# A change to a kernel

A Trainium2 kernel in raw Bass. Each change is traced through the code before it is run; then its result is given, and at the end why.

## The inputs

The reference program's inputs, by name, type and shape:

~~~text
x: float32 [32, 64, 256]
ctx_1024: float32 [32, 1601, 256]
L0_xattn_Wq: float32 [256, 256]
L0_xattn_bq: float32 [256]
L0_xattn_Wk: float32 [256, 256]
L0_xattn_bk: float32 [256]
L0_xattn_Wv: float32 [256, 256]
L0_xattn_bv: float32 [256]
L0_xattn_gamma: float32 [256]
L0_xattn_beta: float32 [256]
L0_attn_w_kv: float32 [256, 512]
L0_attn_w_q: float32 [128, 256]
L0_attn_b_q: float32 [128]
L0_attn_w_out: float32 [256, 256]
L0_attn_b_out: float32 [256]
L0_ffn_router_w: float32 [16, 256]
L0_ffn_router_bias: float32 [16]
L0_ffn_up_proj: float32 [16, 256, 128]
L0_ffn_gate_proj: float32 [16, 256, 128]
L0_ffn_down_proj: float32 [16, 128, 256]
L0_ffn_sh_gate: float32 [256, 256]
L0_ffn_sh_up: float32 [256, 256]
L0_ffn_sh_down: float32 [256, 256]
~~~

## The kernel

This version passes the check below. Parts that the changes do not touch are left out, as marked.

~~~python
from contextlib import ExitStack
import concourse.bass as bass
from concourse import mybir
def perceiver_layer(nc, t, out):
    fp32 = mybir.dt.float32
    i32 = mybir.dt.int32
    u32 = mybir.dt.uint32
    ALU = mybir.AluOpType
    ACT = mybir.ActivationFunctionType
    AX = mybir.AxisListType
    x_in, ctx_in = t["x"], t["ctx_1024"]
    NL, NB, D = x_in.shape
    KEYS = ctx_in.shape[1]
    P = 128
    DH = D // P
    TOK = NL * NB
    PAIRS = TOK // P
    KT = KEYS // P
    TAIL = KEYS - KT * P
    KB = -(-KEYS // 512)
    KW = [min(512, KEYS - 512 * kb) for kb in range(KB)]
    LN_EPS = 1e-5
    TG = 2 * (2 * (KB - 1) + 1)
    TGH = TG // 2
    PH = KB // 2
    PV_LATE = 6
    RING = 3
    QD = t["L0_attn_w_q"].shape[0]
    HEADS = 16
    HD = QD // HEADS
    DV = D // HEADS
    NP = NL // 2 + 1
    Q_SCALE = float(DV) ** -0.5
    NG = TOK // P
    GB = P // NL
    CHUNKS = (4, 5, 5, 2)
    ROWS = 4
    KV_RING = 4
    HG = 6
    GROUPS = [(h, min(HG, HEADS - h)) for h in range(0, HEADS, HG)]
    NE, _, HID = t["L0_ffn_up_proj"].shape
    TOPK = 2
    NK = NG * TOPK
    SLOTS = (TOPK * TOK + NE * (P - 1)) // P
    NOWHERE = TOPK * TOK
    ROW = D + 1
    cross = ExitStack()
    with cross:
        def sb(name, shape, dt=fp32):
            return cross.enter_context(nc.sbuf_tensor(name, shape, dt))
        def sem(name):
            return cross.enter_context(nc.semaphore(name))
        bank = [cross.enter_context(nc.psum_tensor(f"bank{n}", [P, 512], fp32)) for n in range(8)]
        mid = nc.dram_tensor("mid", [TOK, 2 * D], fp32).ap()
        rows_dram = nc.dram_tensor("rows_by_expert", [SLOTS * P, ROW], fp32).ap()
        y_dram = nc.dram_tensor("expert_out", [TOPK * TOK, D], fp32).ap()
# ... lines 57 to 118 left out
        UT = sb("UT", [P, DH, P])
# ... lines 120 to 181 left out
        S = bank[0:KB]
        T = bank[4:6]
        U = bank[6]
        M = bank[7]
# ... lines 186 to 290 left out
        before_done = sem("before_done")
        gap_ready = sem("gap_ready")
        gap_exp = sem("gap_exp")
        gap_sum_ready = sem("gap_sum_ready")
        mix_ready = sem("mix_ready")
        tiles_step = sem("tiles_step")
        first_ready = sem("first_ready")
        place_step = sem("place_step")
        place_ready = sem("place_ready")
        expert_step = sem("expert_step")
        dest_ready = sem("dest_ready")
        scattered = sem("scattered")
        shared_up_done = sem("shared_up_done")
        shared_silu = sem("shared_silu")
        shared_hid_ready = sem("shared_hid_ready")
        shared_done = sem("shared_done")
        shared_added = sem("shared_added")
        rowT_done = sem("rowT_done")
        rowT_copied = sem("rowT_copied")
        dest_copied = sem("dest_copied")
        gu_done = sem("gu_done")
        silu_done = sem("silu_done")
        hid_ready = sem("hid_ready")
        hidT_done = sem("hidT_done")
        hidT_copied = sem("hidT_copied")
        down_done = sem("down_done")
        y_ready = sem("y_ready")
        mixed_ready = sem("mixed_ready")
        out_ready = sem("out_ready")
        written = sem("written")
        kv_loaded = [sem(f"kv_loaded{r}") for r in range(KV_RING)]
        row_loaded = [sem(f"row_loaded{r}") for r in range(ROWS)]
        y_sent = [sem(f"y_sent{r}") for r in range(ROWS)]
        y_loaded = [sem(f"y_loaded{n}") for n in range(len(CHUNKS))]
        block = cross.enter_context(nc.Block())
        TGROUPS = [(kb, b, dh) for kb in range(KB - 1) for b in range(2) for dh in range(DH)] \
            + [(KB - 1, b, None) for b in range(2)]
        USES = [("T", n) for n in range(6)] + [("P", 0), ("T", 6), ("T", 7), ("P", 1)] \
            + [("T", n) for n in range(8, 12)] + [("P", 2), ("T", 12), ("T", 13), ("P", 3)]
        LATE_QUERIES = {1: (2, 0), 3: (2, 1), 5: (3, 0), 10: (3, 1)}
        def count_of(use, i):
            kind, n = USES[use]
            mine = sum(1 for m in range(use % 2, use + 1, 2) if USES[m][0] == kind)
            if kind == "T":
                return (t_dve if use % 2 else t_act), i * TGH + mine
            return (probT_dve if use % 2 else probT_act), (i - 1) * PH + mine
        def done_of(use, i):
            kind, n = USES[use]
            return (t_done, i * TG + (n + 1)) if kind == "T" else (probT_done, (i - 1) * KB + (n + 1))
        def copy_of(use):
            (kind, n), of = USES[use], T[use % 2]
            if kind == "P":
                rows, tiles = (P, 4) if n < KB - 1 else (TAIL, 1)
                return probT[0:rows, 4 * n:4 * n + tiles, :].rearrange("p a b -> p (a b)"), of[0:rows, 0:tiles * P]
            kb, b, dh = TGROUPS[n]
            if dh is None:
                return (ctxT[:, b, :, KT * P:KEYS],
                        of[:, 0:DH * P].rearrange("p (d k) -> p d k", d=DH)[:, :, 0:TAIL])
            return ctxT[:, b, dh, kb * 512:(kb + 1) * 512], of[:, :]
        @block.sync
        def _(sp):
            rows = x_in.rearrange("l b c -> (l b) c").rearrange("(i p) c -> p i c", p=P)
            for to, of in ((wq, "L0_xattn_Wq"), (wk, "L0_xattn_Wk")):
                sp.dma_start(to[:, :, :], t[of].rearrange("(k p) f -> p k f", p=P)).then_inc(qk_loaded, 16)
            for n in range(4):
                sp.dma_start(x_all[:, 4 * n:4 * n + 4, :], rows[:, 4 * n:4 * n + 4, :]).then_inc(x_loaded[n], 16)
            def load(i, r):
                pair = ctx_in[bass.ds(2 * i, 2)]
                sp.dma_start(ring[:, r, :, 0:KT, :].rearrange("p b k c -> p b (k c)"),
                             pair[:, 0:KT * P, :].rearrange("b (p k) c -> p b (k c)", k=KT)).then_inc(ctx_loaded[r], 16)
                sp.dma_start(ring[0:TAIL, r, :, KT, :],
                             pair[:, KT * P:KEYS, :].rearrange("b p c -> p b c")).then_inc(ctx_loaded[r], 16)
            def store(k):
                sp.wait_ge(n1_ready, k + 1)
                cols = mid.rearrange("(g q l) c -> l q g c", g=16, q=4)
                for b in range(2):
                    sp.dma_start(cols[bass.ds(2 * k + b, 1)].squeeze(0),
                                 stage[64 * b:64 * b + 64, :, :].rearrange("p a c -> p (a c)")).then_inc(stored, 16)
            sp.sem_inc(stored, 32)
# ... lines 370 to 394 left out
            def load_group(g, r):
                rows = mid[bass.ds(g * P, P)]
                sp.dma_start(kv_in[:, r, :], rows[:, D:2 * D]).then_inc(kv_loaded[r], 16)
                sp.dma_start(x1_all[:, bass.ds(g, 1), :].squeeze(1), rows[:, 0:D]).then_inc(kv_loaded[r], 16)
            def load_expert(e):
                for a, of in enumerate(("gate", "up")):
                    sp.dma_start(w_gu[:, bass.ds(e, 1), :, a * HID:(a + 1) * HID].squeeze(1),
                                 t[f"L0_ffn_{of}_proj"][bass.ds(e, 1)].squeeze(0).rearrange("(k p) h -> p k h", p=P))\
                        .then_inc(experts_loaded, 16)
                sp.dma_start(w_down[:, bass.ds(e, 1), :].squeeze(1), t["L0_ffn_down_proj"][bass.ds(e, 1)].squeeze(0))\
                    .then_inc(experts_loaded, 16)
            BLANKED = SLOTS // (NG - KV_RING)
            def blank_tiles(s, n):
                sp.dma_start(rows_dram[bass.ds(s * P, n * P)].rearrange("(s p) c -> p s c", p=P),
                             blank[:, :].unsqueeze(1).broadcast_to([P, n, ROW])).then_inc(blanked, 16)
# ... lines 410 to 422 left out
            def load_rows(s, r):
                sp.dma_start(row_in[:, r, :], rows_dram[bass.ds(s * P, P), :]).then_inc(row_loaded[r], 16)
# ... lines 425 to 453 left out
        def _(pool):
# ... lines 455 to 488 left out
            for n in range(4):
                part = slice(4 * n, 4 * n + 4)
                pool.wait_ge(x_mv_ready, 4 * n + 4)
                pool.tensor_scalar(x_var[:, part], x_mv[:, part, 1], LN_EPS, None, ALU.add).then_inc(x_var_ready, 1)
                pool.wait_ge(x_var_ready, n + 1)
                pool.tensor_tensor(x_rstd[:, part], x_var[:, part], m_half[:, part], ALU.pow).then_inc(x_rstd_ready, 1)
            def take_q(i, first=False):
                pool.wait_ge(qT_copied, 2 if first else 8)
                pool.tensor_copy(q_now[:, :, :], qT_all[:, :, bass.ds(i * P, P)]).then_inc(q_now_ready, 1)
            def deviation(k, n):
                pool.wait_ge(mv_ready, 2 * k + (n + 1))
                pool.tensor_tensor(var[:, n:n + 1], mv[:, n, 1:2], eps[:, :], ALU.add).then_inc(var_ready, 1)
                pool.wait_ge(var_ready, 2 * k + (n + 1))
                pool.tensor_tensor(rstd[:, n:n + 1], var[:, n:n + 1], m_half[:, 0:1], ALU.pow).then_inc(rstd_ready, 1)
# ... lines 503 to 524 left out
            def keys_by_head(g):
                pool.wait_ge(k2_copied, g + 1)
                pool.tensor_tensor(k_blk, k_T.unsqueeze(2).broadcast_to([P, GB, HEADS, NP]),
                                   k_mask[:, :].unsqueeze(1).unsqueeze(3).broadcast_to([P, GB, HEADS, NP]),
                                   ALU.mult).then_inc(k_blk_ready, 1)
            def deviation2(k):
                pool.wait_ge(mv2_ready, k + 1)
                pool.tensor_tensor(var[:, 0:1], mv[:, 0, 1:2], eps[:, :], ALU.add).then_inc(var2_ready, 1)
                pool.wait_ge(var2_ready, k + 1)
                pool.tensor_tensor(rstd[:, 0:1], var[:, 0:1], m_half[:, 0:1], ALU.pow).then_inc(rstd2_ready, 1)
            def copy_rows(k):
                pool.wait_ge(n2_ready, k + 1)
                pool.tensor_copy(n2_second[:, bass.ds(k, 1), 0:D].squeeze(1), n2_now).then_inc(n2b_ready, 1)
            def with_bias(g):
                pool.wait_ge(xnT2_done, g + 1)
                pool.tensor_tensor(x1_all[:, bass.ds(g, 1), :].squeeze(1), x1_all[:, bass.ds(g, 1), :].squeeze(1),
                                   bout_b[:, :], ALU.add).then_inc(x1b_ready, 1)
            def turn(i, ahead=True, back3=True, back4=True):
                if ahead:
                    with_bias(i)
                if back4:
                    copy_rows(i - 4)
                if ahead:
                    keys_by_head(i)
                if back3:
                    deviation2(i - 3)
            for k in range(TOPK):
                pool.iota(n2[k][:, :, D].bitcast(i32), pattern=[[P, NG]], base=k * TOK, channel_multiplier=1)\
                    .then_inc(dest_ready, 1)
            for i in range(4):
                turn(i, back3=i >= 3, back4=False)
            with pool.Fori(4, NG) as i:
                turn(i)
            for i in range(NG, NG + 4):
                turn(i, ahead=False, back3=i < NG + 3)
                if i == NG:
                    pool.wait_ge(x2_ready, NG - 3)
# ... lines 562 to 570 left out
            for g in range(NG):
                for k in range(TOPK):
                    c = g * TOPK + k
                    pool.indirect_dma_start(rows_dram, bass.IndirectOffsetOnAxis(ap=place_i[:, c:c + 1], axis=0),
                                            n2[k][:, g, :], None).then_inc(scattered, 16)
            def send(s, r):
                pool.wait_ge(y_ready, s + 1)
                pool.indirect_dma_start(y_dram, bass.IndirectOffsetOnAxis(ap=dest[:, s:s + 1], axis=0), y_sb[:, r, :], None,
                                        bounds_check=TOPK * TOK - 1, oob_is_err=False).then_inc(y_sent[r], 16)
            for n in range(SLOTS):
                send(n, n % ROWS)
        @block.scalar
        def _(act):
# ... lines 584 to 600 left out
            act.copy(bqk_col[:, :], bank[3][:, 300:300 + DH]).then_inc(wqk_copied, 1)
            act.copy(bk_row[:, :], bank[3][:, 0:D + 1]).then_inc(bk_row_copied, 1)
            act.wait_ge(wqk_copied, 2)
            def query_block(n, dc):
                act.wait_ge(qT_done, 2 * n + dc + 1)
                act.activation(qT_all[:, dc, 512 * n:512 * n + 512], bank[6 + dc][:, :], ACT.Identity,
                               bias=bqk_col[:, dc:dc + 1]).then_inc(qT_copied, 1)
            for n in range(4):
                for dh in range(DH):
                    act.wait_ge(xnT_done, n + 1)
                    act.copy(xnT[:, n % 2, dh, :], T[dh][:, :]).then_inc(xnT_copied, 1)
                if 1 <= n <= 2:
                    for dc in range(DH):
                        query_block(n - 1, dc)
            for m, to in enumerate((w_outT, sh_gateT, sh_upT, sh_downT)):
                act.wait_ge(prep_done, m + 1)
                act.copy(to[:, :, :].rearrange("p a b -> p (a b)"), bank[m][:, :]).then_inc(prep_copied, 1)
            def copy_out(i, use):
                act.wait_ge(*done_of(use, i))
                act.copy(*copy_of(use)).then_inc(count_of(use, i)[0], 1)
            def exps(i, kb):
                if kb == 0:
                    act.wait_ge(negmax_ready, i + 1)
                act.activation(prob[:, 512 * kb:512 * kb + KW[kb]], S[kb][:, 0:KW[kb]], ACT.Exp, bias=negmax[:, 0:1],
                               accum_out=sums[:, kb:kb + 1]).then_inc(exp_done, 1)
            def UT_evac(i):
                act.wait_ge(UT_done, i + 1)
                act.copy(UT[:, :, :].rearrange("p a b -> p (a b)"), M[:, 0:D]).then_inc(UT_copied, 1)
            def turn(i, ahead=True, back1=True, back2=True, also=None):
                for use in range(0, len(USES), 2):
                    if ahead if USES[use][0] == "T" else back1:
                        copy_out(i, use)
                    for after in (use, use + 1):
                        if also and after in also:
                            query_block(*also[after])
                    if back1 and 1 <= use // 2 <= KB:
                        exps(i - 1, use // 2 - 1)
                    if back2 and use == 10:
                        UT_evac(i - 2)
            turn(0, back1=False, back2=False, also=LATE_QUERIES)
            turn(1, back2=False)
            with act.Fori(2, PAIRS) as i:
                turn(i)
            turn(PAIRS, ahead=False)
            turn(PAIRS + 1, ahead=False, back1=False)
            def turn(i, p, ahead=True, back1=True, back2=True, back3=True, back4=True):
                if ahead:
                    act.wait_ge(xnT2_done, i + 1)
                    act.copy(x_nT.rearrange("p a b -> p (a b)"), bank[0][:, 0:D]).then_inc(xnT2_copied, 1)
                if back2:
                    act.wait_ge(attnT_done, i - 1)
                    act.copy(attnT[0:HG * NP].rearrange("p a b -> p (a b)"), bank[6][0:HG * NP, 0:len(GROUPS) * P])\
                        .then_inc(attnT_copied, 1)
                if ahead:
                    act.wait_ge(q2_done, i + 1)
                    act.activation(q_T[:, p, :], bank[0][:, D:D + P], ACT.Identity, bias=bq2_col[:, 0:1]).then_inc(q2_copied, 1)
                if back3:
                    act.wait_ge(oT_done, i - 2)
                    act.copy(oT.rearrange("p a b -> p (a b)"), bank[4][:, 0:D]).then_inc(oT_copied, 1)
                if back1:
                    act.wait_ge(shifted_ready, i)
                    act.activation(attn, attn, ACT.Exp).then_inc(exp2_done, 1)
                if ahead:
                    act.wait_ge(qN_done, i + 1)
                    act.copy(q_nat.rearrange("p (h d) -> p h d", h=HEADS),
                             bank[1][:, 0:QD].rearrange("p (d h) -> p h d", h=HEADS)).then_inc(qN_copied, 1)
                if back4:
                    act.wait_ge(n2T_done, i - 3)
                    for dh in range(DH):
                        act.copy(n2T[dh][:, bass.ds((i - 4) * P, P)], bank[6][:, dh * P:dh * P + P]).then_inc(n2T_copied, 1)
                    act.copy(n2_first[:, bass.ds(i - 4, 1), 0:D].squeeze(1), n2_now).then_inc(n2a_ready, 1)
            act.wait_ge(rest_loaded, 112)
            for i in range(4):
                turn(i, i % 2, True, i >= 1, i >= 2, i >= 3, False)
            with act.Fori(2, NG // 2) as it:
                for p in range(2):
                    turn(it * 2 + p, p)
            for i in range(NG, NG + 4):
                turn(i, i % 2, False, i < NG + 1, i < NG + 2, i < NG + 3)
                if i >= NG + 2:
# ... lines 681 to 691 left out
            def turn(s, p, ahead=True, back1=True):
                if ahead:
                    act.wait_ge(rowT_done, s + 1)
                    act.copy(rowT[:, p].rearrange("p a b -> p (a b)"), bank[p][:, 0:D]).then_inc(rowT_copied, 1)
                if back1:
                    act.wait_ge(gu_done, s)
                    act.activation(silu_g[:, 1 - p, :], bank[3 - p][:, 0:HID], ACT.Silu).then_inc(silu_done, 1)
            def hidden_out(k, p):
                act.wait_ge(hidT_done, k + 1)
                act.copy(hidT[:, p, :], bank[4 + p][:, 0:P]).then_inc(hidT_copied, 1)
# ... lines 702 to 711 left out
        def _(pe):
# ... lines 713 to 738 left out
            def queries_turned(n):
                pe.wait_ge(xn_ready, 4 * n + 4)
                if n >= 1:
                    pe.wait_ge(xnT_copied, 2 * n)
                for dh in range(DH):
                    for a in range(4):
                        last = pe.transpose(T[dh][:, a * P:a * P + P], xn_all[:, 4 * n + a, dh * P:dh * P + P], ident[:, :])
                last.then_inc(xnT_done, 1)
            def queries_projected(n, dc):
                pe.wait_ge(xnT_copied, 2 * n + 2)
                if n >= 1:
                    pe.wait_ge(qT_copied, 2 * n - 1 + dc)
                for k in range(DH):
                    last = pe.matmul(bank[6 + dc][:, :], wqk[:, k, dc * P:dc * P + P], xnT[:, n % 2, k, :],
                                     start=k == 0, stop=k == DH - 1)
                last.then_inc(qT_done, 1)
# ... lines 755 to 762 left out
            for m, of in enumerate((w_out, sh_gate, sh_up, sh_down)):
# ... lines 764 to 767 left out
                last.then_inc(prep_done, 1)
            def smalls_turned():
                pe.wait_ge(qT_copied, 8)
                for k in range(DH):
                    pe.transpose(M[:, k * QD:k * QD + QD], w_q[:, k * P:k * P + P], ident[:, :])
                    pe.transpose(M[:, 256 + k * NE:256 + k * NE + NE], router_w[:, k * P:k * P + P], ident[0:NE, 0:NE])
                pe.transpose(M[:, 300:300 + NP], w_kv4, ident[0:NP, 0:NP]).then_inc(prep_done, 1)
            def fill(i, r, use):
                (kind, n), to = USES[use], T[use % 2]
                if kind == "P":
                    pe.wait_ge(exp_done, (i - 1) * KB + (n + 1))
                    for a in range(4 if n < KB - 1 else 1):
                        k = 4 * n + a
                        rows = P if k < KT else TAIL
                        last = pe.transpose(to[0:rows, a * P:a * P + P], prob[:, k * P:k * P + rows], ident[:, :])
                    last.then_inc(probT_done, 1)
                    return
                kb, b, dh = TGROUPS[n]
                if dh is None:
                    for d in range(DH):
                        last = pe.transpose(to[:, d * P:d * P + TAIL], ring[0:TAIL, r, b, KT, d * P:d * P + P],
                                            ident[0:TAIL, 0:TAIL])
                else:
                    for a in range(4):
                        last = pe.transpose(to[:, a * P:a * P + P], ring[:, r, b, 4 * kb + a, dh * P:dh * P + P], ident[:, :])
                last.then_inc(t_done, 1)
            def scores(i, kb, dh):
                if dh == 0:
                    uses = [m for m, (kind, n) in enumerate(USES) if kind == "T" and TGROUPS[n][0] == kb]
                    for m in uses[-2:]:
                        pe.wait_ge(*count_of(m, i))
                    if kb == 0:
                        pe.wait_ge(q_now_ready, i + 1)
                for b in range(2):
                    last = pe.matmul(S[kb][64 * b:64 * b + 64, 0:KW[kb]], q_now[:, dh, 64 * b:64 * b + 64],
                                     ctxT[:, b, dh, 512 * kb:512 * kb + KW[kb]], start=dh == 0, stop=dh == DH - 1)
                if dh == DH - 1:
                    last.then_inc(scores_done, 1)
            def weigh(i, r, k):
                rows = P if k < KT else TAIL
                if k % 4 == 0:
                    pe.wait_ge(*count_of(USES.index(("P", k // 4)), i + 1))
                for b in range(2):
                    last = pe.matmul(U[64 * b:64 * b + 64, 0:D], probT[0:rows, k, 64 * b:64 * b + 64],
                                     ring[0:rows, r, b, k, :], start=k == 0, stop=k == KT)
                if k == KT:
                    last.then_inc(pv_done, 1)
            def flip(i):
                pe.wait_ge(Un_ready, i + 1)
                for dh in range(DH):
                    last = pe.transpose(M[:, dh * P:dh * P + P], Un[:, dh * P:dh * P + P], ident[:, :])
                last.then_inc(UT_done, 1)
            def project(i):
                pe.wait_ge(UT_copied, i + 1)
                for k in range(DH):
                    last = pe.matmul(M[:, D:2 * D], UT[:, k, :], wv[:, k, :], start=k == 0, stop=k == DH - 1)
                last.then_inc(res_done, 1)
            AFTER = {m: [("weigh2", PV_LATE + m)] for m in range(5)}
            AFTER[5] = [("weigh2", k) for k in range(PV_LATE + 5, KT + 1)]
            AFTER[7], AFTER[8] = [("scores", 0, 0)], [("scores", 0, 1)]
            AFTER[9] = [("flip",)]
            AFTER[10], AFTER[11] = [("weigh1", 0), ("weigh1", 1)], [("scores", 1, 0)]
            AFTER[12], AFTER[13] = [("scores", 1, 1), ("project",)], [("weigh1", 2)]
            AFTER[14], AFTER[15], AFTER[16] = [("weigh1", 3)], [("scores", 2, 0)], [("scores", 2, 1)]
            AFTER[17] = [("scores", 3, 0), ("scores", 3, 1)] + [("weigh1", k) for k in range(4, PV_LATE)]
            def turn(i, r, round_, ahead=True, back1=True, back2=True, before="all", also=None):
                def there(use, ahead, back1):
                    return ahead if USES[use][0] == "T" else back1
                was = {"all": (True, True), "first": (True, False), "last": (False, True), "none": (False, False)}[before]
                if ahead:
                    pe.wait_ge(ctx_loaded[r], round_ * 32 + 32)
                for use in range(len(USES)):
                    if there(use, ahead, back1):
                        earlier = [(m, i) for m in range(use - 2, -1, -2) if there(m, ahead, back1)] \
                            + [(m, i - 1) for m in range(len(USES) - 2 + use % 2, -1, -2) if there(m, *was)]
                        if earlier:
                            pe.wait_ge(*count_of(*earlier[0]))
                        fill(i, r, use)
                    if also and use in also:
                        queries_projected(*also[use])
                    for what, *args in AFTER.get(use, ()):
                        if what == "scores" and ahead:
                            scores(i, *args)
                        elif what == "weigh1" and back1:
                            if args[0] == 0 and back2:
                                pe.wait_ge(Un_ready, i - 1)
                            weigh(i - 1, (r - 1) % RING, *args)
                        elif what == "weigh2" and back2:
                            weigh(i - 2, (r - 2) % RING, *args)
                        elif what == "flip" and back2:
                            flip(i - 2)
                        elif what == "project" and back2:
                            project(i - 2)
            pe.wait_ge(xnT_copied, 8)
            pe.wait_ge(prep_copied, 4)
            turn(0, 0, 0, back1=False, back2=False, before="none", also=LATE_QUERIES)
            smalls_turned()
            pe.wait_ge(rest_loaded, 112)
            turn(1, 1, 0, back2=False, before="first")
            pe.wait_ge(smalls_ready, 2 * GB + 2)
            turn(2, 2, 0)
            with pe.Fori(0, (PAIRS - RING) // RING) as it:
                for u in range(RING):
                    turn(it * RING + (RING + u), u, it + 1)
            turn(PAIRS - 1, (PAIRS - 1) % RING, (PAIRS - 1) // RING)
            turn(PAIRS, PAIRS % RING, None, ahead=False)
            turn(PAIRS + 1, (PAIRS + 1) % RING, None, ahead=False, back1=False, before="last")
            def rows_in(i, r, round_):
                pe.wait_ge(kv_loaded[r], round_ * 32 + 32)
                for dh in range(DH):
                    last = pe.transpose(bank[0][:, dh * P:dh * P + P], kv_in[:, r, dh * P:dh * P + P], ident[:, :])
                last.then_inc(xnT2_done, 1)
            def values(i, r):
                by_head = kv_in[:, r, :].rearrange("p (v h) -> p h v", h=HEADS)
                for b in range(GB):
                    last = pe.matmul(bank[2 + b // 2][0:HG * NP, (b % 2) * D:(b % 2) * D + D],
                                     w_rep[:, b, :, :].rearrange("p h n -> p (h n)"), by_head, start=True, stop=True)
                last.then_inc(vrep_done, 1)
            def queries(i):
                pe.wait_ge(xnT2_copied, i + 1)
                for k in range(DH):
                    last = pe.matmul(bank[0][:, D:D + P], w_qT[:, k, :], x_nT[:, k, :], start=k == 0, stop=k == DH - 1)
                last.then_inc(q2_done, 1)
            def query_rows(i, p):
                pe.wait_ge(q2_copied, i + 1)
                pe.transpose(bank[1][:, 0:QD], q_T[:, p, :], ident[:, :]).then_inc(qN_done, 1)
            def keys(i):
                pe.wait_ge(qN_copied, i + 1)
                pe.matmul(bank[1][:, QD:QD + GB * NP], q_nat,
                          w_pick[:, :, :].rearrange("p b n -> p (b n)"), start=True, stop=True).then_inc(k2_done, 1)
            def group_scores(k, p):
                pe.wait_ge(k_blk_ready, k + 1)
                for b in range(GB):
                    last = pe.matmul(bank[5][NL * b:NL * b + NL, 0:HEADS * NP], q_T[:, p, NL * b:NL * b + NL],
                                     k_blk[:, b].rearrange("p h n -> p (h n)"), start=True, stop=True)
                last.then_inc(s2_done, 1)
            def attn_turned(k):
                pe.wait_ge(exp2_done, k + 1)
                flat = attn.rearrange("p h n -> p (h n)")
                for j, (h, n) in enumerate(GROUPS):
                    last = pe.transpose(bank[6][0:n * NP, j * P:j * P + P], flat[:, h * NP:(h + n) * NP], ident[:, :])
                last.then_inc(attnT_done, 1)
            def weighted(k, p):
                pe.wait_ge(attnT_copied, k + 1)
                pe.wait_ge(v_blk_ready, k * 2 + 2)
                for b in range(GB):
                    for j, (h, n) in enumerate(GROUPS):
                        last = pe.matmul(bank[7][NL * b:NL * b + NL, h * DV:(h + n) * DV], attnT[0:n * NP, j, NL * b:NL * b + NL],
                                         v_blk[p][0:n * NP, b, h:h + n, :].rearrange("p h v -> p (h v)"), start=True, stop=True)
                last.then_inc(pv2_done, 1)
            def out_turned(k):
                pe.wait_ge(o_copied, k + 1)
                for dh in range(DH):
                    last = pe.transpose(bank[4][:, dh * P:dh * P + P], o_sb[:, dh * P:dh * P + P], ident[:, :])
                last.then_inc(oT_done, 1)
            def out_product(k):
                pe.wait_ge(oT_copied, k + 1)
                for j in range(DH):
                    last = pe.matmul(bank[4][:, D:2 * D], oT[:, j, :], w_outT[:, j, :], start=j == 0, stop=j == DH - 1)
                last.then_inc(proj_done, 1)
            def normed_turned(k):
                pe.wait_ge(n2_ready, k + 1)
                for dh in range(DH):
                    last = pe.transpose(bank[6][:, dh * P:dh * P + P], n2_now[:, dh * P:dh * P + P], ident[:, :])
                last.then_inc(n2T_done, 1)
            def turn(i, r, round_, first=False, ahead=True, back1=True, back2=True, back3=True, back4=True, back5=True):
                p = r % 2
                if ahead:
                    if not first:
                        pe.wait_ge(q2_copied, i)
                    rows_in(i, r, round_)
                if back2:
                    if back5:
                        pe.wait_ge(n2T_copied, i * 2 - 8)
                    attn_turned(i - 2)
                if ahead:
                    if not first:
                        pe.wait_ge(v_blk_ready, i * 2)
                    values(i, r)
                    queries(i)
                if back1:
                    if back2:
                        pe.wait_ge(shifted_ready, i - 1)
                    group_scores(i - 1, 1 - p)
                if back3:
                    if back4:
                        pe.wait_ge(x2_ready, i - 3)
                    out_turned(i - 3)
                if back2:
                    if back3:
                        pe.wait_ge(o_copied, i - 2)
                    weighted(i - 2, p)
                if ahead:
                    if not first:
                        pe.wait_ge(k2_copied, i)
                    query_rows(i, p)
                if back4:
                    if back5:
                        pe.wait_ge(n2T_copied, i * 2 - 8)
                    normed_turned(i - 4)
                if back3:
                    out_product(i - 3)
                if ahead:
                    keys(i)
# ... lines 972 to 980 left out
            def router(blocks):
                for k in range(DH):
                    for n in blocks:
                        last = pe.matmul(bank[0][NL * n:NL * n + NL, :], router_T[:, k, :], n2T[k][:, 512 * n:512 * n + 512],
                                         start=k == 0, stop=k == DH - 1)
                last.then_inc(logitsT_done, 1)
            def router_turned(blocks, n):
                pe.wait_ge(logitsT_copied, n)
                lo, hi = NL * blocks[0], NL * blocks[-1] + NL
                for a in range(4):
                    last = pe.transpose(bank[7][:, a * P + lo:a * P + hi], logitsT[lo:hi, a * P:a * P + P], ident[lo:hi, lo:hi])
                last.then_inc(logits_done, 1)
            def shared_half(q, a, hc):
                if q >= 1:
                    pe.wait_ge(shared_hid_ready if a else shared_silu, DH * (q - 1) + hc + 1)
                w = sh_upT if a else sh_gateT
                for k in range(DH):
                    last = pe.matmul(bank[1 + DH * a + hc][:, :], w[:, k, hc * P:hc * P + P],
                                     n2T[k][:, 512 * q:512 * q + 512], start=k == 0, stop=k == DH - 1)
                last.then_inc(shared_up_done, 1)
            for i in range(NG, NG + 4):
                turn(i, i % KV_RING, None, False, False, i < NG + 1, i < NG + 2, i < NG + 3)
                if i == NG + 1:
                    router((0, 1, 2))
# ... lines 1005 to 1015 left out
            def shared_up(q):
                for a in range(2):
                    for hc in range(DH):
                        shared_half(q, a, hc)
            def shared_down(q):
                pe.wait_ge(shared_hid_ready, DH * q + DH)
                for a in range(4):
                    m = 4 * q + a
                    if m >= 2:
                        pe.wait_ge(shared_added, m - 1)
                    for hc in range(DH):
                        last = pe.matmul(bank[5 + m % 2][:, 0:D], sh_hid[:, q % 2, hc, a * P:a * P + P], sh_downT[:, hc, :],
                                         start=hc == 0, stop=hc == DH - 1)
                    last.then_inc(shared_done, 1)
# ... lines 1030 to 1041 left out
            def load_experts(round_):
                pe.load(expert_now, experts_i[0:1, bass.ds(round_ * ROWS, ROWS)])
            def next_experts(round_):
                for old, now in zip(expert_old, expert_now[2:]):
                    pe.reg_mov(old, now)
                load_experts(round_)
                up = [pe.snap(reg, min_val=0, max_val=NE - 1) for reg in expert_now]
                return up, [pe.snap(reg, min_val=0, max_val=NE - 1) for reg in expert_old] + up[0:2]
            def expert_of(s):
                return pe.value_load(experts_i[0:1, s + 1:s + 2], min_val=0, max_val=NE - 1)
            def rows_T(s, r, round_):
                pe.wait_ge(row_loaded[r], round_ * 16 + 16)
                for dh in range(DH):
                    last = pe.transpose(bank[r % 2][:, dh * P:dh * P + P], row_in[:, r, dh * P:dh * P + P], ident[:, :])
                last.then_inc(rowT_done, 1)
            def gate_up(s, p, e):
                pe.wait_ge(rowT_copied, s + 1)
                for k in range(DH):
                    last = pe.matmul(bank[2 + p][:, 0:2 * HID], rowT[:, p, k, :], w_gu[:, bass.ds(e, 1), k, :].squeeze(1),
                                     start=k == 0, stop=k == DH - 1)
                last.then_inc(gu_done, 1)
            def hidden_T(s, p):
                pe.wait_ge(hid_ready, s + 1)
                pe.transpose(bank[4 + p][:, 0:P], hid[:, p, :], ident[:, :]).then_inc(hidT_done, 1)
            def back(s, p, e, first=False):
                pe.wait_ge(hidT_copied, s + 1)
                if not first:
                    pe.wait_ge(y_ready, s - 1)
                pe.matmul(bank[6 + p][:, 0:D], hidT[:, p, :], w_down[:, bass.ds(e, 1), :].squeeze(1), start=True, stop=True)\
                    .then_inc(down_done, 1)
            def turn(s, r, round_, ahead=True, back1=True, back2=True, back3=True, back5=True, experts=None):
                p = r % 2
                if ahead:
                    rows_T(s, r, round_)
                if back1:
                    gate_up(s - 1, 1 - p, experts[0][r] if experts else expert_of(s - 1))
                if back3:
                    back(s - 3, 1 - p, experts[1][r] if experts else expert_of(s - 3), first=not back5)
                if back2:
                    hidden_T(s - 2, p)
            pe.wait_ge(expert_step, 4)
# ... lines 1083 to 1098 left out
        def _(dve):
            def x_statistics(n):
                dve.wait_ge(x_loaded[n], 16)
                for a in range(4 * n, 4 * n + 4):
                    dve.bn_stats(x_stats[:, a, :], x_all[:, a, :]).then_inc(x_stat_ready, 1)
                for a in range(4 * n, 4 * n + 4):
                    dve.wait_ge(x_stat_ready, a + 1)
                    dve.bn_aggr(x_mv[:, a, :], x_stats[:, a, :]).then_inc(x_mv_ready, 1)
            def x_normed(n):
                dve.wait_ge(x_rstd_ready, n + 1)
                for a in range(4 * n, 4 * n + 4):
                    dve.tensor_scalar(xn_all[:, a, :], x_all[:, a, :], x_mv[:, a, 0:1], x_rstd[:, a:a + 1],
                                      ALU.subtract, ALU.mult).then_inc(xn_ready, 1)
            def small_operands():
                dve.wait_ge(prep_done, 5)
                dve.wait_ge(zeroed, 6)
                for b in range(GB):
                    mine = slice(NL * b, NL * b + NL)
                    dve.tensor_copy(w_pick[mine, b, :], M[mine, 300:300 + NP]).then_inc(smalls_ready, 1)
                    dve.tensor_copy(w_rep[mine, b, :, :], M[mine, 300:300 + NP].unsqueeze(1).broadcast_to([NL, HG, NP]))\
                        .then_inc(smalls_ready, 1)
                dve.tensor_copy(w_qT[:, :, :].rearrange("p a b -> p (a b)"), M[:, 0:DH * QD]).then_inc(smalls_ready, 1)
                dve.tensor_copy(router_T[:, :, 0:NE], M[:, 256:256 + DH * NE].rearrange("p (k e) -> p k e", k=DH))\
                    .then_inc(smalls_ready, 1)
# ... lines 1123 to 1130 left out
            def copy_out(i, use):
                dve.wait_ge(*done_of(use, i))
                dve.tensor_copy(*copy_of(use)).then_inc(count_of(use, i)[0], 1)
            def block_max(i, kb):
                dve.wait_ge(scores_done, i * KB + (kb + 1))
                dve.tensor_reduce(blockmax[:, kb:kb + 1], S[kb][:, 0:KW[kb]], AX.X, ALU.max).then_inc(blockmax_ready, 1)
            def row_max(i):
                dve.wait_ge(blockmax_ready, i * KB + KB)
                dve.tensor_reduce(rowmax[:, :], blockmax[:, :], AX.X, ALU.max).then_inc(rowmax_ready, 1)
                dve.wait_ge(rowmax_ready, i + 1)
                dve.tensor_tensor(topped[:, :], rowmax[:, :], shift[:, bass.ds(i, 1)], ALU.add).then_inc(topped_ready, 1)
                dve.wait_ge(topped_ready, i + 1)
                dve.tensor_tensor(negmax[:, :], shift[:, bass.ds(i, 1)], topped[:, :], ALU.subtract).then_inc(negmax_ready, 1)
            def row_sum(k):
                dve.wait_ge(exp_done, k * KB + KB)
                dve.tensor_reduce(rowsum[:, :], sums[:, :], AX.X, ALU.add).then_inc(rowsum_ready, 1)
                dve.wait_ge(rowsum_ready, k + 1)
                dve.reciprocal(rinv[:, :], rowsum[:, :]).then_inc(rinv_ready, 1)
            def normalise(k):
                dve.wait_ge(pv_done, k + 1)
                dve.wait_ge(rinv_ready, k + 1)
                dve.tensor_scalar(Un[:, :], U[:, 0:D], rinv[:, 0:1], None, ALU.mult).then_inc(Un_ready, 1)
            def residual(k):
                dve.wait_ge(res_done, k + 1)
                dve.tensor_tensor(res[:, :], M[:, D:2 * D], xn_all[:, bass.ds(k, 1), :].squeeze(1), ALU.add).then_inc(res_ready, 1)
                dve.wait_ge(res_ready, k + 1)
                dve.bn_stats(stats[:, 0, :], res[:, :]).then_inc(stat_ready, 1)
                dve.wait_ge(stat_ready, 2 * k + 1)
                dve.tensor_copy(seen[:, :], stats[:, 0, 0:1])
                dve.bn_aggr(mv[:, 0, :], stats[:, 0, :]).then_inc(mv_ready, 1)
                dve.wait_ge(mv_ready, 2 * k + 1)
                dve.scalar_tensor_tensor(scaled[:, :], res[:, :], mv[:, 0, 0:1], gamma_b[:, :],
                                         ALU.subtract, ALU.mult).then_inc(scaled_ready, 1)
            def first_norm(k):
                dve.wait_ge(scaled_ready, k + 1)
                dve.wait_ge(rstd_ready, 2 * k + 1)
                dve.wait_ge(stored, k * 32 + 32)
                dve.scalar_tensor_tensor(stage[:, 0, :], scaled[:, :], rstd[:, 0:1], x_all[:, bass.ds(k, 1), :].squeeze(1),
                                         ALU.mult, ALU.add).then_inc(x1_ready, 1)
                dve.wait_ge(x1_ready, k + 1)
                dve.bn_stats(stats[:, 1, :], stage[:, 0, :]).then_inc(stat_ready, 1)
                dve.wait_ge(stat_ready, 2 * k + 2)
                dve.tensor_copy(seen[:, :], stats[:, 1, 0:1])
                dve.bn_aggr(mv[:, 1, :], stats[:, 1, :]).then_inc(mv_ready, 1)
            def second_norm(k):
                dve.wait_ge(rstd_ready, 2 * k + 2)
                dve.tensor_scalar(stage[:, 1, :], stage[:, 0, :], mv[:, 1, 0:1], rstd[:, 1:2],
                                  ALU.subtract, ALU.mult).then_inc(n1_ready, 1)
            def turn(i, ahead=True, back1=True, back2=True, back3=True):
                for use in range(1, len(USES), 2):
                    if ahead if USES[use][0] == "T" else back1:
                        copy_out(i, use)
                    if use == 3 and back3:
                        first_norm(i - 3)
                    if use == 5 and back2:
                        normalise(i - 2)
                    if use == 9:
                        if back1:
                            row_sum(i - 1)
                        if ahead:
                            block_max(i, 0)
                        if back3:
                            second_norm(i - 3)
                    if use == 13:
                        if ahead:
                            block_max(i, 1)
                        if back2:
                            residual(i - 2)
                if ahead:
                    block_max(i, 2)
                    block_max(i, 3)
                    row_max(i)
            for a in range(PAIRS):
                if a >= 1:
                    dve.wait_ge(dot_ready, a)
                dve.tensor_tensor_reduce(out=dotted[:, :], in0=xn_all[:, a, :], in1=bk_row[:, 0:D], scale=1.0,
                                         scalar=bk_row[:, D:D + 1], op0=ALU.mult, op1=ALU.add,
                                         accum_out=shift[:, a:a + 1]).then_inc(dot_ready, 1)
            dve.wait_ge(dot_ready, PAIRS)
            dve.sem_inc(shift_ready, PAIRS)
            turn(0, back1=False, back2=False, back3=False)
            small_operands()
            turn(1, back2=False, back3=False)
            dve.wait_ge(rest_loaded, 112)
            dve.wait_ge(xnb_ready, 2)
            turn(2, back3=False)
            with dve.Fori(3, PAIRS) as i:
                turn(i)
            turn(PAIRS, ahead=False)
            turn(PAIRS + 1, ahead=False, back1=False)
            turn(PAIRS + 2, ahead=False, back1=False, back2=False)
            scores_ = bank[5][:, 0:HEADS * NP].rearrange("p (h n) -> p h n", h=HEADS)
            wide = [P, HEADS, NP]
            def shifted(k):
                dve.wait_ge(s2_done, k + 1)
                dve.tensor_reduce(head_max[:, :], scores_, AX.X, ALU.max).then_inc(head_max_ready, 1)
                dve.wait_ge(head_max_ready, k + 1)
                dve.tensor_tensor(attn, scores_, head_max[:, :].unsqueeze(2).broadcast_to(wide), ALU.subtract)\
                    .then_inc(shifted_ready, 1)
            def normed(k, first=False):
                dve.wait_ge(rstd2_ready, k + 1)
                if not first:
                    dve.wait_ge(n2T_done, k)
                    dve.wait_ge(n2a_ready, k)
                    dve.wait_ge(n2b_ready, k)
                dve.tensor_scalar(n2_now, x2_all[:, bass.ds(k, 1), :].squeeze(1),
                                  mv[:, 0, 0:1], rstd[:, 0:1], ALU.subtract, ALU.mult).then_inc(n2_ready, 1)
            def head_sums(k):
                dve.wait_ge(exp2_done, k + 1)
                dve.tensor_reduce(head_sum[:, :], attn, AX.X, ALU.add).then_inc(head_sum_ready, 1)
            def head_inverse(k):
                dve.wait_ge(head_sum_ready, k + 1)
                dve.wait_ge(o_copied, k)
                dve.reciprocal(head_inv[:, :], head_sum[:, :]).then_inc(head_inv_ready, 1)
            def divided(k):
                dve.wait_ge(pv2_done, k + 1)
                dve.wait_ge(head_inv_ready, k + 1)
                dve.tensor_tensor(o_sb.rearrange("p (v h) -> p h v", h=HEADS), bank[7][:, 0:D].rearrange("p (h v) -> p h v", v=DV),
                                  head_inv[:, :].unsqueeze(2).broadcast_to([P, HEADS, DV]), ALU.mult).then_inc(o_copied, 1)
            def values_by_head(i, p):
                rows = HG * NP
                dve.wait_ge(vrep_done, i + 1)
                for a in range(2):
                    dve.tensor_tensor(v_blk[p][0:rows, 2 * a:2 * a + 2],
                                      bank[2 + a][0:rows, :].rearrange("p (b h v) -> p b h v", b=2, h=HEADS),
                                      v_mask[0:rows, :].unsqueeze(1).unsqueeze(3).broadcast_to([rows, 2, HEADS, DV]),
                                      ALU.mult).then_inc(v_blk_ready, 1)
            def keys_out(i):
                dve.wait_ge(k2_done, i + 1)
                dve.tensor_copy(k_T, bank[1][:, QD:QD + GB * NP].rearrange("p (b n) -> p b n", b=GB)).then_inc(k2_copied, 1)
            def summed(k):
# ... lines 1262 to 1270 left out
                dve.bn_aggr(mv[:, 0, :], stats[:, 0, :]).then_inc(mv2_ready, 1)
            def turn(i, p, ahead=True, back1=True, back2=True, back3=True, back4=True):
                if back4:
                    normed(i - 4, first=back4 == "first")
                if back1:
                    shifted(i - 1)
                if ahead:
                    if back2:
                        dve.wait_ge(pv2_done, i - 1)
                    values_by_head(i, p)
                    if back1:
                        dve.wait_ge(k_blk_ready, i)
                    keys_out(i)
                if back1:
                    head_sums(i - 1)
                if back2:
                    divided(i - 2)
                if back1:
                    if back2:
                        head_inverse(i - 1)
                    else:
                        dve.wait_ge(head_sum_ready, i)
                        dve.reciprocal(head_inv[:, :], head_sum[:, :]).then_inc(head_inv_ready, 1)
                if back3:
                    summed(i - 3)
            dve.wait_ge(masks_ready, 11)
# ... lines 1297 to 1303 left out
            def top_values(n, first, size):
                dve.wait_ge(logits_done, n)
                by_block = [P, size, GB, NE]
                last = slice(first, first + size)
                dve.tensor_tensor(logits.rearrange("p (n a) e -> p n a e", n=4)[:, last],
                                  bank[7][:, :].rearrange("p (a n e) -> p n a e", a=4, e=NL)[:, last, :, 0:NE],
                                  rbias_b[:, :].unsqueeze(1).unsqueeze(1).broadcast_to(by_block), ALU.add).then_inc(logits_ready, 1)
                dve.wait_ge(logits_ready, n)
                for g in range(4 * first, 4 * (first + size)):
                    dve.max(best[:, g, :], logits[:, g, :]).then_inc(best_ready, 1)
            def top_places(first, size):
                for g in range(4 * first, 4 * (first + size)):
                    dve.wait_ge(best_ready, g + 1)
                    dve.max_index(best_at[:, g, :], best[:, g, :], logits[:, g, :]).then_inc(best_at_ready, 1)
# ... lines 1318 to 1322 left out
            def shared_hidden(q):
                for hc in range(DH):
                    dve.wait_ge(shared_silu, DH * q + hc + 1)
                    dve.wait_ge(shared_up_done, 2 * DH * q + DH + hc + 1)
                    if q >= 2:
                        dve.wait_ge(shared_done, 4 * (q - 1))
                    dve.tensor_tensor(sh_hid[:, q % 2, hc, :], bank[1 + DH + hc][:, :], sh_silu[:, hc, :], ALU.mult)\
                        .then_inc(shared_hid_ready, 1)
            def shared_add(q):
                for m in range(4 * q, 4 * q + 4):
                    dve.wait_ge(shared_done, m + 1)
                    dve.tensor_tensor(x2_all[:, m, :], x2_all[:, m, :], bank[5 + m % 2][:, 0:D], ALU.add).then_inc(shared_added, 1)
# ... lines 1335 to 1348 left out
            dve.wait_ge(before_done, 1)
            dve.tensor_scalar(tiles_i[:, :], bank[0][:, 0:NE], float(P - 1), None, ALU.add).then_inc(tiles_step, 1)
            dve.wait_ge(tiles_step, 1)
            dve.tensor_single_scalar(tiles_h[:, :], tiles_i[:, :], P.bit_length() - 1, ALU.logical_shift_right).then_inc(tiles_step, 1)
# ... lines 1353 to 1375 left out
            dve.wait_ge(expert_step, 2)
            dve.tensor_scalar(expert_m[:, :], expert_f[:, :], float(NE - 1), None, ALU.min).then_inc(expert_step, 1)
            dve.wait_ge(expert_step, 3)
            dve.tensor_copy(experts_i[:, 1:SLOTS + 2], expert_m[:, :]).then_inc(expert_step, 1)
# ... lines 1380 to 1383 left out
            dve.wait_ge(gap_exp, 1)
            dve.tensor_scalar(gap_s[:, :], gap_e[:, :], 1.0, None, ALU.add).then_inc(gap_sum_ready, 1)
            dve.wait_ge(gap_sum_ready, 1)
            dve.reciprocal(mix[:, 0, :], gap_s[:, :]).then_inc(mix_ready, 1)
            dve.wait_ge(mix_ready, 1)
            dve.tensor_tensor(mix[:, 1, :], gap_e[:, :], mix[:, 0, :], ALU.mult).then_inc(mix_ready, 1)
            def dest_of(s, r, round_):
                dve.wait_ge(row_loaded[r], round_ * 16 + 16)
                dve.tensor_copy(dest[:, bass.ds(s, 1)], row_in[:, r, D:ROW].bitcast(u32)).then_inc(dest_copied, 1)
            def hidden(s, p):
                dve.wait_ge(silu_done, s + 1)
                dve.tensor_tensor(hid[:, p, :], bank[2 + p][:, HID:2 * HID], silu_g[:, p, :], ALU.mult).then_inc(hid_ready, 1)
            def result(s, r, round_, first=False):
                if not first:
                    dve.wait_ge(y_sent[r], round_ * 16)
                dve.wait_ge(down_done, s + 1)
                dve.tensor_copy(y_sb[:, r, :], bank[6 + r % 2][:, 0:D]).then_inc(y_ready, 1)
            def turn(s, r, round_, first=False):
                dest_of(s, r, round_)
                hidden(s - 1, (r - 1) % 2)
                result(s - 3, (r - 3) % ROWS, round_ - (1 if r < 3 else 0), first)
# ... lines 1405 to 1432 left out
_INS = ["x", "ctx_1024", "L0_xattn_Wq", "L0_xattn_bq", "L0_xattn_Wk", "L0_xattn_bk", "L0_xattn_Wv", "L0_xattn_bv",
# ... lines 1434 to 1436 left out
def kernel(**inputs):
# ... lines 1438 to 1443 left out
    for name in _INS:
        a = _np.ascontiguousarray(inputs[name])
        arrays[f"in_{name}_dram"] = a
        tensors[name] = nc.dram_tensor(f"in_{name}_dram", a.shape, _mybir.dt.from_np(a.dtype), kind="ExternalInput").ap()
    shape = inputs["x"].shape
    out = nc.dram_tensor("out_dram", shape, _mybir.dt.from_np(_np.dtype("float32")), kind="ExternalOutput").ap()
# ... lines 1450 to 1453 left out
~~~

## The check

Each version is built for the chip and then run in the instruction-level simulator with its race detector on. The run must end, and the outputs must be finite and agree with the reference within bounds. A version can fail by a data race, a semaphore race, a deadlock, NaN or inf, wrong values, a read of memory that it has not written, or a refusal by the build. The simulator fills memory that was never written with NaN and refuses most reads of bytes that still belong to an earlier tile. The race detector takes semaphore waits and drains, with what follows from them, as order. Queue order serves between TensorE's matmuls and transposes, except in the row-tile case below; on another engine it does not order a compute instruction's write after an earlier compute instruction's read, whatever the distance. It also counts as data races, when nothing orders them, two engines on one PSUM bank and 32-partition quadrant, reads included; two matmuls from different row tiles of one tiling mode into one bank and quadrant; and two Pool instructions in which different Q7 cores both read or both write the same 16 partitions, the cores being counted from each operand's start partition. A wait on an engine's compute instruction covers its earlier compute instructions. Most reads of SBUF or PSUM bytes last written under another tensor's name are refused, padding included.

## Change 1, to the kernel above

~~~diff
--- before.py
+++ after.py
@@ -327,7 +327,7 @@
             + [(KB - 1, b, None) for b in range(2)]
         USES = [("T", n) for n in range(6)] + [("P", 0), ("T", 6), ("T", 7), ("P", 1)] \
             + [("T", n) for n in range(8, 12)] + [("P", 2), ("T", 12), ("T", 13), ("P", 3)]
-        LATE_QUERIES = {1: (2, 0), 3: (2, 1), 5: (3, 0), 10: (3, 1)}
+        LATE_QUERIES = ({1: (2, 0), 3: (2, 1)}, {0: (3, 0), 2: (3, 1)})
         def count_of(use, i):
             kind, n = USES[use]
             mine = sum(1 for m in range(use % 2, use + 1, 2) if USES[m][0] == kind)
@@ -637,8 +637,8 @@
                         exps(i - 1, use // 2 - 1)
                     if back2 and use == 10:
                         UT_evac(i - 2)
-            turn(0, back1=False, back2=False, also=LATE_QUERIES)
-            turn(1, back2=False)
+            turn(0, back1=False, back2=False, also=LATE_QUERIES[0])
+            turn(1, back2=False, also=LATE_QUERIES[1])
             with act.Fori(2, PAIRS) as i:
                 turn(i)
             turn(PAIRS, ahead=False)
@@ -833,6 +833,7 @@
             def turn(i, r, round_, ahead=True, back1=True, back2=True, before="all", also=None):
                 def there(use, ahead, back1):
                     return ahead if USES[use][0] == "T" else back1
+                smalls_after = None
                 was = {"all": (True, True), "first": (True, False), "last": (False, True), "none": (False, False)}[before]
                 if ahead:
                     pe.wait_ge(ctx_loaded[r], round_ * 32 + 32)
@@ -845,6 +846,10 @@
                         fill(i, r, use)
                     if also and use in also:
                         queries_projected(*also[use])
+                        if also[use] == (3, 1):
+                            smalls_after = use + 4
+                    if smalls_after == use:
+                        smalls_turned()
                     for what, *args in AFTER.get(use, ()):
                         if what == "scores" and ahead:
                             scores(i, *args)
@@ -860,10 +865,9 @@
                             project(i - 2)
             pe.wait_ge(xnT_copied, 8)
             pe.wait_ge(prep_copied, 4)
-            turn(0, 0, 0, back1=False, back2=False, before="none", also=LATE_QUERIES)
-            smalls_turned()
+            turn(0, 0, 0, back1=False, back2=False, before="none", also=LATE_QUERIES[0])
             pe.wait_ge(rest_loaded, 112)
-            turn(1, 1, 0, back2=False, before="first")
+            turn(1, 1, 0, back2=False, before="first", also=LATE_QUERIES[1])
             pe.wait_ge(smalls_ready, 2 * GB + 2)
             turn(2, 2, 0)
             with pe.Fori(0, (PAIRS - RING) // RING) as it:
@@ -1209,8 +1213,8 @@
             dve.wait_ge(dot_ready, PAIRS)
             dve.sem_inc(shift_ready, PAIRS)
             turn(0, back1=False, back2=False, back3=False)
+            turn(1, back2=False, back3=False)
             small_operands()
-            turn(1, back2=False, back3=False)
             dve.wait_ge(rest_loaded, 112)
             dve.wait_ge(xnb_ready, 2)
             turn(2, back3=False)
~~~

### Trace

1. Hunks in order.
   - `LATE_QUERIES` becomes a pair of dicts: turn 0 gets (2,0) after use 1 and (2,1) after use 3; turn 1 gets (3,0) after use 0 and (3,1) after use 2. Touches banks 6 and 7, `qT_done`, `qT_copied`, `qT_all`.
   - Scalar: turns 0 and 1 take their own dict.
   - PE `turn`: new local `smalls_after = None`.
   - PE `turn`: after (3,1) it is set to use + 4 = 6, and `smalls_turned()` is called at that use. Touches bank 7 (M) and `prep_done`.
   - PE: the call between turns 0 and 1 goes, with its wait `qT_copied, 8`; turn 1 gets `also`.
   - DVE: `small_operands()` moves from before turn 1 to after it. Touches M, `w_pick`, `w_rep`, `w_qT`, `router_T`, `smalls_ready`.

2. Do PE and Scalar emit the query blocks in the same order? PE calls `queries_projected(*also[use])` at every use: turn 0 gives (2,0), (2,1); turn 1 gives (3,0), (3,1). Scalar steps even uses and tests `for after in (use, use + 1)`: turn 0 finds 1 during use 0 and 3 during use 2; turn 1 finds 0 during use 0 and 2 during use 2. The orders match. `act.wait_ge(qT_done, 2 * n + dc + 1)` wants 5, 6, 7, 8, and each projection adds one. Blocks 0 and 1 make up the first four on both engines.

3. Is bank 6 or 7 overwritten before its previous query is copied? `pe.wait_ge(qT_copied, 2 * n - 1 + dc)` gives 5 for (3,0) and 6 for (3,1). Copy 5 is (2,0) out of bank 6; copy 6 is (2,1) out of bank 7. Both banks are free by then. The stationary and moving operands, `wqk` and `xnT[:, 1]`, need `xnT_copied` 8, already waited for before turn 0, and nothing printed rewrites `xnT` afterwards.

4. Is there a cycle in turn 1? PE order: fill 0, (3,0), fill 1, fill 2, (3,1), fill 3, and so on. Fill 0 needs the last T copy on bank 4 from turn 0 (`before="first"`). Scalar does that copy in turn 0, with no need of turn 1. Fill 2 needs Scalar's copy of use 0 in turn 1, which precedes its `query_block(3, 0)`. Scalar then waits `qT_done` 7, issued by PE right after fill 0. Scalar's copy of use 2 waits for fill 2, then for `qT_done` 8, then comes `exps(0, 0)` with `negmax_ready` 1. That value comes from DVE `row_max(0)` at the end of DVE turn 0, fed by PE turn 0's scores. All of it moves forward.

5. Fill 6 is ("P", 0), waiting `exp_done` 1, which Scalar produces after the (3,1) copy. Next `smalls_after == use` fires at 6, and `smalls_turned` waits `qT_copied` 8. Scalar has copied (3,1) before `exps(0, 0)`, so the count is reached. `smalls_after` stays None in every other turn because `also` is None or lacks (3,1); the comparison with an integer use is then false, including in the Fori body.

6. The removed call carried the wait on `qT_copied` 8, which also guarded U (bank 6) before `weigh(0, ...)`. In turn 1 `weigh1` starts at AFTER[10], with `start=k == 0` into bank 6. The last Scalar read there is `query_block(3, 0)`, copy 7. The wait at use 6 covers it before use 10. Uses 7 and 8 touch only `S[0]`. No PE write to bank 6 slips in between.

7. Pool: `take_q` waits `qT_copied` 2 for the first pair and 8 for the others. `scores(1, 0, 0)` at use 7 waits `q_now_ready` 2. With the count 8 now reached after use 2 of turn 1, this is before use 7, so that edge is no cycle. Turn 0's scores want only `q_now_ready` 1, whose threshold is 2. Columns 0:128 of `qT_all` come from copies 1 and 2, while the late blocks write columns 1024:2048, so the first `take_q` overlaps nothing in flight.

8. Could something needed by PE before use 2 of turn 1 sit behind Pool's wait for 8? PE waits `rest_loaded` 112 and `ctx_loaded[1]` there. The issue of the rest loads is in left-out lines, as are the calls of `take_q`. The printed `ctx` loads go on the sync queue. No printed line ties either to `qT_copied`, so no cycle can be shown.

9. M (bank 7) in turn 1. Writers: (3,1) after use 2, then the small transposes at use 6. Scalar's read of (3,1) is finished by the wait for 8. `flip`, `project` and `UT_evac` all need `back2`, false in turn 1. Both writers are TensorE; of the small transposes those of `router_w` and `w_kv4` use fewer rows (NE, NP), but among themselves they are the same series as before. Against the full-height projection they are separated by completion, since copy 8 required `qT_done` 8.

10. DVE reads of M: `dve.wait_ge(prep_done, 5)`; increments 1 to 4 come from the preparation and the fifth from the last small transpose. Matmuls complete in program order, as the Trainium skill's tensor engine page states, so the fifth increment covers the others. Does DVE turn 1 need anything after the smalls? It copies odd uses, does `row_sum(0)`, four `block_max(1, ...)` and `row_max(1)`; all are fed by PE turn 1, Scalar turn 1 and earlier. PE turn 1 never waits for `smalls_ready`. The wait `pe.wait_ge(smalls_ready, 2 * GB + 2)` comes before turn 2: two per b plus two increments, so the count is exact. DVE reaches it after its turn 1 without any PE turn 2 product. No deadlock.

11. PE's next write to M is `flip(0)` at use 9 of turn 2, after that wait: the reads are ordered before it. Scalar's first later read of bank 7, `UT_evac(0)`, waits `UT_done` 1, itself after `flip(0)`. So DVE and Scalar do not meet on the bank.

12. The written operands: `w_pick`, `w_rep`, `w_qT`, `router_T` are read by PE only in the later phase. `zeroed` 6 is still waited before writing. The delayed writes therefore lose no reader that is printed.

13. The delayed reads: `w_q`, `router_w` and `w_kv4` are now read in the middle of turn 1. Between the old and new positions Scalar may write `ctxT`, `qT_all`, `prob`, `sums` and DVE `ctxT`, among others. `w_kv4` is written without indexing, as views are; its definition is left out. Whether it shares bytes with `prob` or `ctxT` cannot be told. For `w_q` and `router_w` the allocations are left out too. Nothing printed makes this an overwrite.

14. Semaphores: `qT_copied` and `qT_done` have one incrementing engine each, and counts only grow. `prep_done` likewise comes from PE alone. No wait can be met by another engine's increment.

15. Weighing: no printed line leads to a fault. The riskiest access is `weigh(0, ...)` into bank 6 in turn 1, just after the relocated query copy; `pe.wait_ge(qT_copied, 8)` in `smalls_turned` at use 6 closes it. The remaining doubts are the left-out definition of `w_kv4` and the left-out issue of the rest loads. The forecast is that the version passes.

Verdict before the run: it passes the check (chance of passing: 87 in 100).

### Result

The version passed the check.

## Why change 1 passed

A near version deadlocked:

~~~text
DeadlockException: Deadlock detected!
simulate(): machine quiescent with 41 timeline(s) still parked — deadlock:
  core 0 I-1138: parked on SemWait { wait: SyncWait { sync_type: semaphore, id: 130, ant_name: Some("t_done"), wait_mode: sem_ge_imm, wait_value: Some(19), wait_reg: None }, receive_overhead_ns: 8 }
  core 0 I-1679: parked on SemWait { wait: SyncWait { sync_type: semaphore, id: 132, ant_name: Some("t_dve"), wait_mode: sem_ge_imm, wait_value: Some(8), wait_reg: None }, receive_overhead_ns: 29 }
[cut]
~~~

From that version to this one:

~~~diff
--- before.py
+++ after.py
@@ -1214,6 +1214,6 @@
             dve.sem_inc(shift_ready, PAIRS)
             turn(0, back1=False, back2=False, back3=False)
+            turn(1, back2=False, back3=False)
             small_operands()
-            turn(1, back2=False, back3=False)
             dve.wait_ge(rest_loaded, 112)
             dve.wait_ge(xnb_ready, 2)
~~~

The order of PE and DVE inside turn 1 could most easily have broken. The small transposes now run at use 6 of PE turn 1. To get there, PE must first pass fill 3, which waits for DVE's copy of use 1: `t_dve` 7 + 1 = 8. `small_operands()` opens with `dve.wait_ge(prep_done, 5)`, and the fifth increment comes from those transposes.

With DVE's `turn(1, ...)` first, the copy is made, PE reaches use 6, and the smalls follow. PE asks for `smalls_ready` only before `turn(2, 2, 0)`, whose `flip(0)` is the next write of `M`.

The near version differs only in having `small_operands()` before DVE's turn 1. Its message shows a wait for `t_dve` 8, which is PE's wait before fill 3. It also shows a wait for `t_done` 19 = 14 + 5, Scalar's wait for use 4 of turn 1. DVE is likely parked on `prep_done` 5, but that entry is not among the printed ones. The rule comes from the code: a queue blocked at a wait cannot run the later copy that the producer of that wait needs.

The moved query blocks hold because `smalls_turned` waits for `qT_copied` 8 before bank 7 is rewritten, and before `weigh(0, ...)` writes bank 6.

On a chip. No chip run of this version is shown, and a pass in the simulator leaves that open.

The trace in hindsight. The forecast was right. Step 10 decided it: DVE turn 1 needs nothing from the smalls, and PE waits for `smalls_ready` only before turn 2. Steps 4 and 5 left out PE's need of `t_dve` 8 at fill 3, the edge that the near version broke.

Step 6 is false in "Uses 7 and 8 touch only `S[0]`": their fills also write banks 5 and 4. Its conclusion on bank 6 stands.

Steps 7, 8 and 13 rested on left-out lines: the calls of `take_q`, the issue of the rest loads, and the definitions of `w_kv4`, `w_q` and `router_w`. The pass settles those doubts for the simulator.

To carry over. When a producer call is moved into the middle of a pipelined turn on one engine, check that the consumer's wait on the other engine's queue stands after every copy that the producer's turn needs to reach the new position.
